# A change to a kernel

A Trainium2 kernel in Tile for eight cores. Each change is traced through the code before it is run; then its result is given, and at the end why.

## The reference

~~~python
import numpy as np
import jax
import jax.numpy as jnp
def _softmax(x, axis=-1):
    return jax.nn.softmax(x, axis=axis)
def _gelu(x):
    return jax.nn.gelu(x, approximate=True)
def _silu(x):
    return jax.nn.silu(x)
def _sigmoid(x):
    return jax.nn.sigmoid(x)
def _layernorm(x, axis=-1, eps=1e-05):
    m = jnp.mean(x, axis=axis, keepdims=True)
    v = jnp.var(x, axis=axis, keepdims=True)
    return (x - m) / jnp.sqrt(v + eps)
def _scatter_add(tgt, idx, src, axis=0):
    return tgt.at[idx].add(src)
def _segment_sum(src, seg, n):
    return jax.ops.segment_sum(src, seg, n)
kernel_name = 'mk_flamingo_gated_d1_seqx_r4_bcc993'
def setup_float32(seed: int=0):
    np.random.seed(seed)
    _w = jnp.asarray
    def _rec_inputs():
        import jax
        import jax.numpy as jnp
        _rk = jax.random.key(0)
        x = -0.000125 + 0.9999 * jax.random.normal(jax.random.fold_in(_rk, 1), (4, 512, 512), jnp.float32)
        _lenS = 512 - jax.random.randint(jax.random.fold_in(_rk, 7), (4,), 0, max(1, 512 // 4) + 1, jnp.int32)
        _lenS2 = 512 - jax.random.randint(jax.random.fold_in(_rk, 8), (4,), 0, max(1, 512 // 4) + 1, jnp.int32)
        fside_BxS2xS2_0 = -3.05549e-07 + 0.0199987 * jax.random.normal(jax.random.fold_in(_rk, 11), (4, 512, 512), jnp.float32)
        _ctx_1024P = jax.random.normal(jax.random.fold_in(_rk, 12), (4, 16, 256), jnp.float32)
        _ctx_1024c = jax.random.dirichlet(jax.random.fold_in(_rk, 512), 0.3 * jnp.ones((16,), jnp.float32), (4, 512))
        _ctx_1024t = jnp.einsum('bsk,bkd->bsd', _ctx_1024c, _ctx_1024P)
        _ctx_1024t = _ctx_1024t * jax.lax.rsqrt(jnp.mean(jnp.square(_ctx_1024t)) + 1e-12) * 0.953939
        ctx_1024 = 6.82029e-06 + 0.0200006 * (_ctx_1024t + 0.3 * jax.random.normal(jax.random.fold_in(_rk, 612), (4, 512, 256), jnp.float32))
        _g = jax.random.normal(jax.random.fold_in(_rk, 9001), (2, 1), jnp.float32)
        _g = jnp.sign(_g) * jnp.maximum(jnp.abs(_g), 1.0) + (_g == 0) * 1.0
        g_xattn = _g[0]
        g_ffn = _g[1]
        return (x, fside_BxS2xS2_0, ctx_1024, g_xattn, g_ffn)
    x, fside_BxS2xS2_0, ctx_1024, g_xattn, g_ffn = _rec_inputs()
    def _L0_xattn_setup():
        import jax, jax.numpy as jnp
        import numpy as np
        EPS = 1e-06
        QMAX = 127.0
        def _smooth_quant_linear(x, w):
            amax_x = jnp.max(jnp.abs(x), axis=0)
            amax_w = jnp.max(jnp.abs(w), axis=0)
            s = jnp.sqrt(jnp.maximum(amax_x, EPS) / jnp.maximum(amax_w, EPS))
            s = jnp.maximum(s, EPS)
            xs = x / s
            ws = w * s
            x_scale = jnp.maximum(jnp.max(jnp.abs(xs), axis=-1, keepdims=True), EPS) / QMAX
            w_scale = jnp.maximum(jnp.max(jnp.abs(ws), axis=-1, keepdims=True), EPS) / QMAX
            x_q = jnp.clip(jnp.round(xs / x_scale), -QMAX, QMAX)
            w_q = jnp.clip(jnp.round(ws / w_scale), -QMAX, QMAX)
            return x_q @ w_q.T * x_scale * w_scale.T
        def _expert_forward(xe, guw, dw):
            h = _smooth_quant_linear(xe, guw)
            gate, up = jnp.split(h, 2, axis=-1)
            a = jax.nn.silu(gate) * up
            return _smooth_quant_linear(a, dw)
        key = jax.random.key(0)
        k1, k2, k3 = jax.random.split(key, 3)
        E, T, D, I = (8, 512, 512, 256)
        x = jax.random.normal(k1, (E, T, D), dtype=jnp.float32)
        gate_up_weight = jax.random.normal(k2, (E, 2 * I, D), dtype=jnp.float32) * 0.02
        down_weight = jax.random.normal(k3, (E, D, I), dtype=jnp.float32) * 0.02
        return {'x': x, 'gate_up_weight': gate_up_weight, 'down_weight': down_weight}
    _L0_xattn_all = _L0_xattn_setup()
    _L0_xattn_in = {k: v for k, v in _L0_xattn_all.items() if k in ()}
    del _L0_xattn_all
    def _L0_ffn_setup():
        import jax, jax.numpy as jnp
        import numpy as np
        TOP_K = 2
        key = jax.random.key(0)
        ks = jax.random.split(key, 5)
        B, S, D, M, E = (4, 512, 512, 512, 8)
        x = jax.random.normal(ks[0], (B, S, D), dtype=jnp.float32)
        gate_kernel = jax.random.normal(ks[1], (D, E), dtype=jnp.float32) / np.sqrt(D)
        wi_0 = jax.random.normal(ks[2], (E, D, M), dtype=jnp.float32) / np.sqrt(D)
        wi_1 = jax.random.normal(ks[3], (E, D, M), dtype=jnp.float32) / np.sqrt(D)
        wo = jax.random.normal(ks[4], (E, M, D), dtype=jnp.float32) / np.sqrt(M)
        return {'x': x, 'gate_kernel': gate_kernel, 'wi_0': wi_0, 'wi_1': wi_1, 'wo': wo}
    _L0_ffn_all = _L0_ffn_setup()
    _L0_ffn_in = {k: v for k, v in _L0_ffn_all.items() if k in ('gate_kernel', 'wi_0', 'wi_1', 'wo')}
    del _L0_ffn_all
    return {'x': x, 'fside_BxS2xS2_0': fside_BxS2xS2_0, 'ctx_1024': ctx_1024, 'g_xattn': g_xattn, 'g_ffn': g_ffn, 'L0_ffn_gate_kernel': _L0_ffn_in['gate_kernel'], 'L0_ffn_wi_0': _L0_ffn_in['wi_0'], 'L0_ffn_wi_1': _L0_ffn_in['wi_1'], 'L0_ffn_wo': _L0_ffn_in['wo']}
def reference_float32(x, fside_BxS2xS2_0, ctx_1024, g_xattn, g_ffn, L0_ffn_gate_kernel, L0_ffn_wi_0, L0_ffn_wi_1, L0_ffn_wo):
    import jax
    import jax.numpy as jnp
    def _L0_xattn_ref(x, gate_up_weight, down_weight):
        import jax, jax.numpy as jnp
        import numpy as np
        EPS = 1e-06
        QMAX = 127.0
        def _smooth_quant_linear(x, w):
            amax_x = jnp.max(jnp.abs(x), axis=0)
            amax_w = jnp.max(jnp.abs(w), axis=0)
            s = jnp.sqrt(jnp.maximum(amax_x, EPS) / jnp.maximum(amax_w, EPS))
            s = jnp.maximum(s, EPS)
            xs = x / s
            ws = w * s
            x_scale = jnp.maximum(jnp.max(jnp.abs(xs), axis=-1, keepdims=True), EPS) / QMAX
            w_scale = jnp.maximum(jnp.max(jnp.abs(ws), axis=-1, keepdims=True), EPS) / QMAX
            x_q = jnp.clip(jnp.round(xs / x_scale), -QMAX, QMAX)
            w_q = jnp.clip(jnp.round(ws / w_scale), -QMAX, QMAX)
            return x_q @ w_q.T * x_scale * w_scale.T
        def _expert_forward(xe, guw, dw):
            h = _smooth_quant_linear(xe, guw)
            gate, up = jnp.split(h, 2, axis=-1)
            a = jax.nn.silu(gate) * up
            return _smooth_quant_linear(a, dw)
        return jax.vmap(_expert_forward)(x, gate_up_weight, down_weight)
    def _L0_ffn_ref(x, gate_kernel, wi_0, wi_1, wo):
        import jax, jax.numpy as jnp
        import numpy as np
        TOP_K = 2
        E = gate_kernel.shape[-1]
        gate_logits = jnp.einsum('bsd,de->bse', x, gate_kernel)
        top_k_weights, top_k_indices = jax.lax.top_k(gate_logits, TOP_K)
        top_k_weights = jax.nn.softmax(top_k_weights.astype(jnp.float32), axis=-1).astype(x.dtype)
        combine_w = jnp.sum(jax.nn.one_hot(top_k_indices, E, dtype=x.dtype) * top_k_weights[..., None], axis=-2)
        h0 = jnp.einsum('bsd,edm->bsem', x, wi_0)
        h1 = jnp.einsum('bsd,edm->bsem', x, wi_1)
        h = jax.nn.silu(h0) * h1 * combine_w[..., None]
        out = jnp.einsum('bsem,emd->bsd', h, wo)
        return out
    x = x + jnp.tanh(g_xattn[0]) * _L0_xattn_ref(_layernorm(x, axis=-1), fside_BxS2xS2_0, ctx_1024)
    x = x + jnp.tanh(g_ffn[0]) * _L0_ffn_ref(_layernorm(x, axis=-1), L0_ffn_gate_kernel, L0_ffn_wi_0, L0_ffn_wi_1, L0_ffn_wo)
    return x
_drawn_inputs = setup_float32
def setup_float32(seed=0):
    import zlib
    import numpy as np
    out = dict(_drawn_inputs(seed))
    spreads = {}
    factors = {}
    for name, (base, spread) in spreads.items():
        noise = np.random.default_rng([zlib.crc32(name.encode()), seed]).standard_normal(out[name].shape)
        drawn = base * np.exp(spread * noise) if base else spread * noise
        out[name] = jnp.asarray(drawn.astype(out[name].dtype))
    for name, factor in factors.items():
        out[name] = (out[name] * factor).astype(out[name].dtype)
    return out
def setup_inputs():
    return {k: jnp.asarray(v).astype(jnp.bfloat16) for k, v in setup_float32(0).items()}
def reference(**inputs):
    out = reference_float32(**{k: v.astype(jnp.float32) for k, v in inputs.items()})
    return jax.tree.map(lambda v: v.astype(jnp.bfloat16), out)
~~~

## The kernel

This version passes the check below. Lines that stand in the diff are not repeated here, as marked.

~~~python
import ml_dtypes
import numpy as np
import concourse.bass as bass
from concourse import mybir
from concourse.replica_groups import PhysicalAddress, get_dma_mask_from_physical, logical_to_physical_core_id
F32 = mybir.dt.float32
BF16 = mybir.dt.bfloat16
F16 = mybir.dt.float16
U32 = mybir.dt.uint32
ALU = mybir.AluOpType
AF = mybir.ActivationFunctionType
AX = mybir.AxisListType
EPS = 1e-6
# ... lines 14 to 28 stand in the diff
    nc = tc.nc
    out = outs[0]
    V, S, G, T = nc.vector, nc.scalar, nc.gpsimd, nc.tensor
    P = 128
    ident_np = np.eye(128, dtype=np.float32)
    upper_np = np.triu(np.ones((128, 128), dtype=np.float32), 1)
    iota_np = np.broadcast_to(np.arange(128, dtype=np.float32) - BIG, (128, 128))
    const_np = np.ascontiguousarray(np.concatenate([ident_np, upper_np, iota_np], axis=1).astype(ml_dtypes.bfloat16))
    const_dram = nc.inline_tensor(const_np, "consts")
    with (
        tc.sbuf_pool(name="w", bufs=1) as wp,
        tc.sbuf_pool(name="s", bufs=1) as sp,
        tc.sbuf_pool(name="t", bufs=2) as tp,
# ... lines 42 to 68 stand in the diff
        wload = []
# ... lines 70 to 75 stand in the diff
        phalf = sp.tile([P, 16], F32, name="phalf")
        G.memset(phalf[:, 0:8], 0.5)
        G.memset(phalf[:, 8:16], -0.5)
        magic_t = sp.tile([P, 2], F32, name="magic_t")
        G.memset(magic_t[:, 0:1], MAGIC)
        G.memset(magic_t[:, 1:2], -MAGIC)
# ... lines 82 to 117 stand in the diff
                    lo[:, 1, :].rearrange("p (k a) -> p k a", a=1).to_broadcast([P, nk, 128]),
# ... lines 119 to 271 stand in the diff
            st2 = small(12, "ln2_st")
            mv2 = sp.tile([P, 2, 2], F32, name="ln2_mv")
# ... lines 274 to 289 stand in the diff
                for c in range(4):
                    T.matmul(lg_ps[:, t, :], lhsT=xoT[:, t, c, :], rhs=gk_sb[:, c, :], start=(c == 0), stop=False)
                for c in range(4):
                    T.matmul(lg_ps[:, t, :], lhsT=dlT[:, t, c, :], rhs=gk_sb[:, c, :], start=False, stop=(c == 3))
                V.scalar_tensor_tensor(z[:, t, :], gneg[:], mv2[:, t, 0:1], lg_ps[:, t, :], op0=ALU.mult, op1=ALU.add)
                V.max(vmax[:, t, :], z[:, t, :])
                V.max_index(imax[:, t, :], vmax[:, t, :], z[:, t, :])
            ve2 = small(2, "ve2")
            V.tensor_scalar(ve2[:], mv2[:, :, 1], LN_EPS, None, op0=ALU.add)
            rstd2 = small(2, "rstd2")
            G.tensor_tensor(rstd2[:], ve2[:], phalf[:, 8:10], op=ALU.pow)
            nmr2 = small(2, "nmr2")
            V.scalar_tensor_tensor(nmr2[:], mv2[:, :, 0], -1.0, rstd2[:], op0=ALU.mult, op1=ALU.mult)
            xb = sp.tile([P, 2, 512], BF16, name="xb")
            for t in range(2):
                S.activation(xb[:, t, :], x1[:, t, :], AF.Identity, bias=nmr2[:, t:t + 1], scale=rstd2[:, t:t + 1])
            imf = sp.tile([P, 2, 2], F32, name="imf")
            V.tensor_copy(imf[:], imax[:, :, 0:2])
            oh = sp.tile([P, 2, 2, 8], F32, name="oh")
            for t in range(2):
                for k in range(2):
# ... lines 311 to 321 stand in the diff
            npen = sp.tile([P, 2, 8], F32, name="npen")
            V.tensor_scalar(npen[:], mask[:], BIG, -2.0 * BIG, op0=ALU.mult, op1=ALU.add)
            V.tensor_tensor(pos[:], npen[:], pos_ps[:], op=ALU.add)
            dv = small(2, "dv")
            V.tensor_tensor(dv[:], vmax[:, :, 1], vmax[:, :, 0], op=ALU.subtract)
            dr = small(2, "dr")
            V.tensor_tensor(dr[:], dv[:], rstd2[:], op=ALU.mult)
            th = small(2, "th")
            S.activation(th[:], dr[:], AF.Tanh, scale=0.5)
            cwt = sp.tile([P, 2, 2], F32, name="cwt")
            V.tensor_scalar(cwt[:, 0, :], th[:], -0.5, 0.5, op0=ALU.mult, op1=ALU.add)
            V.tensor_scalar(cwt[:, 1, :], th[:], 0.5, 0.5, op0=ALU.mult, op1=ALU.add)
            V.tensor_scalar(cwt[:], cwt[:], tg[:, 1:2], None, op0=ALU.mult)
            cw = sp.tile([P, 2, 8], F32, name="cw")
            for j in range(2):
                V.tensor_scalar(cw[:, j, :], oh[:, j, 0, :], cwt[:, 0, j:j + 1], None, op0=ALU.mult)
                V.scalar_tensor_tensor(cw[:, j, :], oh[:, j, 1, :], cwt[:, 1, j:j + 1], cw[:, j, :], op0=ALU.mult, op1=ALU.add)
            cmax = small(1, "cmax")
            V.tensor_reduce(cmax[:], cnt_ps[:], axis=AX.X, op=ALU.max)
            over = small(1, "over", U32)
            V.tensor_scalar(over[:], cmax[:], float(C), None, op0=ALU.is_gt)
        s1_pool.__exit__(None, None, None)
        cc_bufs = sp.tile([P, 2, 8, 512], BF16, name="every")
        y2 = [sp.tile([P, 512], BF16, name=f"y2_{k}") for k in range(2)]
        hhs, pTs = [], []
        with tc.psum_pool(name="ps2", bufs=1) as pp:
            for e in range(8):
                pe_ = tp.tile([P, 2, C], BF16, name="pe_", tag="pe_", bufs=3)
                for j in range(2):
                    V.tensor_scalar(pe_[:, j, :], iota_b[:, 0:C], pos[:, j, e:e + 1], None, op0=ALU.is_equal)
                xg_ps = pp.tile([P, 4, C], F32, name="xg_ps", tag="xg", bufs=2)
                for c in range(4):
                    for j in range(2):
                        T.matmul(xg_ps[:, c, :], lhsT=xb[:, j, c * 128:(c + 1) * 128], rhs=pe_[:, j, :], start=(j == 0), stop=(j == 1))
                xg = tp.tile([P, 4, C], BF16, name="xg", tag="xg", bufs=3)
                V.tensor_copy(xg[:], xg_ps[:])
                h0 = pp.tile([P, 4, C], F32, name="h0", tag="h0", bufs=2)
                for m in range(4):
                    for c in range(4):
                        T.matmul(h0[:, m, :], lhsT=wi0[e][:, c, m * 128:(m + 1) * 128], rhs=xg[:, c, :], start=(c == 0), stop=(c == 3))
                sg = tp.tile([P, 4, C], F32, name="sg2", tag="sg2", bufs=2)
                S.activation(sg[:], h0[:], AF.Silu)
                h1 = pp.tile([P, 4, C], F32, name="h1", tag="h1", bufs=2)
                for m in range(4):
                    for c in range(4):
                        T.matmul(h1[:, m, :], lhsT=wi1[e][:, c, m * 128:(m + 1) * 128], rhs=xg[:, c, :], start=(c == 0), stop=(c == 3))
                hh = sp.tile([P, 4, C], BF16, name=f"hh{e}")
                V.tensor_tensor(hh[:], sg[:], h1[:], op=ALU.mult)
                hhs.append(hh)
                pc_ = tp.tile([P, 2, C], BF16, name="pc_", tag="pc_", bufs=3)
                for j in range(2):
                    V.tensor_scalar(pc_[:, j, :], iota_b[:, 0:C], pos[:, j, e:e + 1], cw[:, j, e:e + 1], op0=ALU.is_equal, op1=ALU.mult)
                pT_ps = pp.tile([C, 256], BF16, name="pT_ps", tag="pT", bufs=1)
                for j in range(2):
                    T.transpose(pT_ps[:, j * 128:(j + 1) * 128], pc_[:, j, :], ident_b[:])
                pT = sp.tile([C, 256], BF16, name=f"pT{e}")
                S.copy(pT[:], pT_ps[:])
                pTs.append(pT)
        n_over = nc.values_load(over[0:1, 0:1], min_val=0, max_val=1)
        with tc.If(n_over > 0, preferred_fallthrough_block=False):
            with (
                tc.sbuf_pool(name="ov", bufs=1) as op_,
                tc.psum_pool(name="ps3", bufs=1) as pp,
                tc.For_i(0, 8) as e,
            ):
                wl = []
                for nm in ("wi0", "wi1", "wo"):
                    w_ = op_.tile([P, 4, 512], BF16, name="ov_" + nm)
                    nc.sync.dma_start(out=w_[:], in_=ins[keys[nm]][bass.ds(e, 1)].rearrange("a (c p) m -> p (a c) m", p=P))
                    wl.append(w_)
                psel = op_.tile([P, 2, 2], F32, name="psel")
                V.tensor_copy(psel[:, 0, :], pos[:, :, bass.ds(e, 1)].rearrange("p a b -> p (a b)"))
                V.tensor_copy(psel[:, 1, :], cw[:, :, bass.ds(e, 1)].rearrange("p a b -> p (a b)"))
                for base in (C, C + 128):
                    po = op_.tile([P, 2], F32, name=f"po{base}")
                    V.tensor_scalar(po[:], psel[:, 0, :], -float(base), None, op0=ALU.add)
                    pg = op_.tile([P, 2, 128], BF16, name=f"pg{base}")
                    pc = op_.tile([P, 2, 128], BF16, name=f"pc{base}")
                    for j in range(2):
                        V.tensor_scalar(pg[:, j, :], iota_f[:], po[:, j:j + 1], None, op0=ALU.is_equal)
                        V.tensor_scalar(pc[:, j, :], iota_f[:], po[:, j:j + 1], psel[:, 1, j:j + 1], op0=ALU.is_equal, op1=ALU.mult)
                    xg_ps = pp.tile([P, 4, 128], F32, name="oxg", tag="oxg", bufs=1)
                    for c in range(4):
                        for j in range(2):
                            T.matmul(xg_ps[:, c, :], lhsT=xb[:, j, c * 128:(c + 1) * 128], rhs=pg[:, j, :], start=(j == 0), stop=(j == 1))
                    xg = op_.tile([P, 4, 128], BF16, name=f"oxg{base}")
                    V.tensor_copy(xg[:], xg_ps[:])
                    hp = []
                    for i in range(2):
                        h_ = pp.tile([P, 4, 128], F32, name=f"oh{i}", tag=f"oh{i}", bufs=1)
                        for m in range(4):
                            for c in range(4):
                                T.matmul(h_[:, m, :], lhsT=wl[i][:, c, m * 128:(m + 1) * 128], rhs=xg[:, c, :], start=(c == 0), stop=(c == 3))
                        hp.append(h_)
                    sg = op_.tile([P, 4, 128], F32, name=f"osg{base}")
                    S.activation(sg[:], hp[0][:], AF.Silu)
                    hh = op_.tile([P, 4, 128], BF16, name=f"ohh{base}")
                    V.tensor_tensor(hh[:], sg[:], hp[1][:], op=ALU.mult)
                    yp = pp.tile([P, 512], F32, name="oyp", tag="oyp", bufs=1)
                    for m in range(4):
                        T.matmul(yp[:], lhsT=hh[:, m, :], rhs=wl[2][:, m, :], start=(m == 0), stop=(m == 3))
                    ys = op_.tile([P, 512], BF16, name=f"oys{base}")
                    S.copy(ys[:], yp[:])
                    pT_ps = pp.tile([P, 256], BF16, name="opT", tag="opT", bufs=1)
                    for j in range(2):
                        T.transpose(pT_ps[:, j * 128:(j + 1) * 128], pc[:, j, :], ident_b[:])
                    pT = op_.tile([P, 256], BF16, name=f"opT{base}")
                    S.copy(pT[:], pT_ps[:])
                    for j in range(2):
                        cb = pp.tile([P, 512], F32, name="ocb", tag="ocb", bufs=1)
                        T.matmul(cb[:], lhsT=pT[:, j * 128:(j + 1) * 128], rhs=ys[:], start=True, stop=True)
                        V.tensor_tensor(x1[:, j, :], cb[:], x1[:, j, :], op=ALU.add)
        ov = out.rearrange("b (h j p) (k d) -> k p (b h) j d", p=P, j=2, k=2)
        every = cc_bufs
        with (
            tc.psum_pool(name="ps4", bufs=1) as pp,
            tc.collective(replica_groups=[list(range(8))], shared_outs=[every[:]], sems=2) as cc,
        ):
            for k in range(2):
                comb = [pp.tile([P, 256], F32, name=f"comb{j}", tag=f"comb{j}", bufs=2) for j in range(2)]
                for e in range(8):
                    yp = pp.tile([C, 256], F32, name="yp", tag="yp", bufs=3)
                    for m in range(4):
                        T.matmul(yp[:], lhsT=hhs[e][:, m, :], rhs=wo[e][:, m, k * 256:(k + 1) * 256], start=(m == 0), stop=(m == 3))
                    ys = tp.tile([C, 256], BF16, name="ys", tag="ys", bufs=4)
                    if e % 2:
                        S.copy(ys[:], yp[:])
                    else:
                        V.tensor_copy(ys[:], yp[:])
                    for j in range(2):
                        T.matmul(comb[j][:], lhsT=pTs[e][:, j * 128:(j + 1) * 128], rhs=ys[:], start=(e == 0), stop=(e == 7))
                for j in range(2):
                    V.tensor_tensor(y2[k][:, j * 256:(j + 1) * 256], comb[j][:], x1[:, j, k * 256:(k + 1) * 256], op=ALU.add)
                for arm in tc.SwitchCoreId([mybir.EngineType.Pool, mybir.EngineType.SP], n=128):
                    rank = arm.logical % 8
                    base = arm.logical - rank
                    dst = PhysicalAddress.from_phys(logical_to_physical_core_id(base))
                    if rank:
                        m = get_dma_mask_from_physical(arm.pa.phys, dst.phys)
                        cc.remote_dma(every[:, k, rank, :], y2[k][:], remote_sem=cc.sems[k], pid=dst.pnc, routing_id=dst.rid, dma_engine_mask=m)
                    else:
                        tot = sum(get_dma_mask_from_physical(logical_to_physical_core_id(base + r), dst.phys).bit_count() for r in range(1, 8))
                        nc.sync.dma_start(out=ov[k, :, 0, :, :], in_=y2[k][:].rearrange("p (j d) -> p j d", j=2))
                        if k == 0:
                            cc.wait_entry_barrier(synchronizes=[every[:]])
                        cc.wait_inc(cc.sems[k], tot, acquire=[every[:, k, :, :]])
                        for r in range(1, 8):
                            nc.sync.dma_start(out=ov[k, :, r, :, :], in_=every[:, k, r, :].rearrange("p (j d) -> p j d", j=2))
~~~

## The check

Each version is built for the chip and then run in the instruction-level simulator with its race detector on. The run must end, and the outputs must be finite and agree with the reference within bounds. A version can fail by a data race, a semaphore race, a deadlock, NaN or inf, wrong values, a read of memory that it has not written, or a refusal by the build. The simulator fills memory that was never written with NaN and refuses most reads of bytes that still belong to an earlier tile. Tile gives a tile its slot at its first write; tiles of one tag take their slots in the order in which the code first writes them, while other ready work may be reordered; a deadlock over slots is found when the kernel is built.

## Change 1, to the kernel above

~~~diff
--- before.py
+++ after.py
@@ -14,15 +14,11 @@
 LN_EPS = 1e-5
 MAGIC = 1536.0
 C = 96
-EARLY = 12
+AHEAD = (2, 6, 8, 11)
 BIG = 256.0
 def input_shard_spec():
     ab = ("core_a", "core_b")
-    return {
-        "x": (ab, None, None),
-        "fside_BxS2xS2_0": (ab, None, None),
-        "ctx_1024": (ab, None, None),
-    }
+    return {k: (ab, "hbm", None) for k in ("x", "fside_BxS2xS2_0", "ctx_1024")}
 def phys_of(arm, r):
     return PhysicalAddress.from_phys(logical_to_physical_core_id(arm.logical - arm.logical % 8 + r))
 def kernel(tc, ins, outs):
@@ -42,27 +38,24 @@
     ):
         s1_pool = tc.sbuf_pool(name="s1", bufs=1)
         sq = s1_pool.__enter__()
-        half_act = nc.scalar.snap(nc.scalar.partition_id() % 2)
-        half = nc.sync.snap(nc.sync.partition_id() % 2)
+        nc.scalar.preload_act_table(AF.Silu)
         cst = sp.tile([P, 384], BF16, name="cst")
-        x_sb = sq.tile([P, 4, 512], BF16, name="x_sb")
-        fs_sb = sq.tile([P, 4, 512], BF16, name="fs_sb")
-        ctx_sb = sq.tile([P, 4, 256], BF16, name="ctx_sb")
         x_own = sq.tile([P, 2, 512], BF16, name="x_own")
+        fs_sb = sq.tile([P, 2, 512], BF16, name="fs_sb")
+        ctx_sb = sq.tile([P, 2, 256], BF16, name="ctx_sb")
         gk_sb = sp.tile([P, 4, 8], BF16, name="gk_sb")
         g_sb = sp.tile([P, 2], BF16, name="g_sb")
-        xv = ins["x"].rearrange("a t d -> (a t) d")
-        fv = ins["fside_BxS2xS2_0"].rearrange("a t d -> (a t) d")
-        nc.gpsimd.dma_start(out=cst[:], in_=const_dram[:, :])
+        xv = ins["x"].rearrange("a (j p) d -> p (a j) d", p=P)
         for k in range(2):
-            nc.sync.dma_start(out=x_sb[:, 2 * k:2 * k + 2, :], in_=xv[256 * k:256 * k + 256, :].rearrange("(j p) d -> p j d", p=P))
-        for k in range(2):
-            nc.sync.dma_start(out=fs_sb[:, 2 * k:2 * k + 2, :], in_=fv[256 * k:256 * k + 256, :].rearrange("(j p) d -> p j d", p=P))
+            nc.sync.dma_start(out=x_own[:, k, :], in_=xv[:, k, :])
+        nc.scalar.dma_start(out=cst[:], in_=const_dram[:, :])
+        nc.scalar.dma_start(out=fs_sb[:], in_=ins["fside_BxS2xS2_0"].rearrange("a (j p) d -> p (a j) d", p=P))
         nc.sync.dma_start(out=ctx_sb[:], in_=ins["ctx_1024"].rearrange("a (j p) d -> p (a j) d", p=P))
-        nc.sync.dma_start(out=x_own[:], in_=xv[bass.ds(half * 256, 256), :].rearrange("(j p) d -> p j d", p=P))
         nc.sync.dma_start(out=gk_sb[:], in_=ins["L0_ffn_gate_kernel"].rearrange("(c p) e -> p c e", p=P))
         nc.sync.dma_start(out=g_sb[:, 0:1], in_=ins["g_xattn"].rearrange("(a b) -> a b", a=1).to_broadcast([P, 1]))
         nc.sync.dma_start(out=g_sb[:, 1:2], in_=ins["g_ffn"].rearrange("(a b) -> a b", a=1).to_broadcast([P, 1]))
+        half_act = nc.scalar.snap(nc.scalar.partition_id() % 2)
+        half_dve = nc.vector.snap(nc.vector.partition_id() % 2)
         keys = {"wi0": "L0_ffn_wi_0", "wi1": "L0_ffn_wi_1", "wo": "L0_ffn_wo"}
         wts = {nm: [wp.tile([P, 4, 512], BF16, name=f"{nm}_{e}") for e in range(8)] for nm in keys}
         order = [(nm, e) for e in range(8) for nm in ("wi0", "wi1")] + [("wo", e) for e in range(8)]
@@ -70,6 +63,10 @@
         for nm, e in order:
             wload.append(nc.sync.dma_start(out=wts[nm][e][:], in_=ins[keys[nm]][e].rearrange("(c p) m -> p c m", p=P)))
         wi0, wi1, wo = wts["wi0"], wts["wi1"], wts["wo"]
+        def loads_after(inst, k):
+            end = AHEAD[k + 1] if k + 1 < len(AHEAD) else len(wload)
+            for w_ in wload[AHEAD[k]:end]:
+                tc.add_manual_dep(w_.ins, inst.ins.name, mybir.DependencyInfo(mybir.DependencyClass.Sync, mybir.DependencyReason.DATA), reason="the exchange goes first")
         ident_b = cst[:, 0:128]
         upper_b = cst[:, 128:256]
         iota_b = cst[:, 256:384]
@@ -82,36 +79,45 @@
         ones_b = sp.tile([P, P], BF16, name="ones_b")
         G.memset(ones_b[:], 1.0)
         ident_h = sp.tile([P, P], F16, name="ident_h")
-        G.tensor_copy(ident_h[:], ident_b)
         ident_f = sp.tile([P, P], F32, name="ident_f")
-        G.tensor_copy(ident_f[:], ident_b)
         iota_f = sp.tile([P, P], F32, name="iota_f")
-        G.tensor_copy(iota_f[:], iota_b)
         iota8 = sp.tile([P, 8], F32, name="iota8")
-        G.tensor_scalar(iota8[:], iota_b[:, 0:8], BIG, None, op0=ALU.add)
         tg = sp.tile([P, 2], F32, name="tg")
-        S.activation(tg[:], g_sb[:], AF.Tanh)
         def small(n, nm, dt=F32):
             return sp.tile([P, n], dt, name=nm)
-        with tc.psum_pool(name="ps1", bufs=1) as pp:
+        exr = sp.tile([P, 10], F32, name="exr")
+        amr = sp.tile([P, 2], F32, name="amr")
+        wbuf = sq.tile([P, 2, 514], F32, name="wbuf")
+        cbuf = sq.tile([P, 2, 512], F32, name="cbuf")
+        def send(cc, k, dst_of, src_of, count=16):
+            for arm in tc.SwitchCoreId([mybir.EngineType.Pool], n=128):
+                h = arm.logical % 2
+                dst = phys_of(arm, (arm.logical % 8) ^ 1)
+                m = get_dma_mask_from_physical(arm.pa.phys, dst.phys)
+                cc.remote_dma(dst_of(h), src_of(h), remote_sem=cc.sems[k], pid=dst.pnc, routing_id=dst.rid, dma_engine_mask=m)
+        with (
+            tc.psum_pool(name="ps1", bufs=1) as pp,
+            tc.collective(replica_groups=[list(range(8))], shared_outs=[exr[:], amr[:], wbuf[:], cbuf[:]], sems=4, stream="pair") as cc,
+        ):
+            def bank(shape, dt, nm, tag):
+                return pp.tile(shape, dt, name=nm, tag=tag, bufs=4 if tag == "a" else 3)
             def smooth(ax, rw, nk, nm):
-                ra = sp.tile([P, 2, nk], F32, name="ra_" + nm)
-                for h in range(2):
-                    V.tensor_tensor(ra[:, h, :], ax[:], rw[:], op=ALU.mult)
+                ra = small(nk, "ra_" + nm)
+                V.tensor_tensor(ra[:], ax, rw, op=ALU.mult)
                 si = sp.tile([P, 2, nk], F32, name="si_" + nm)
-                ex = phalf[:].rearrange("p (h k) -> p h k", h=2)[:, :, 0:nk]
-                G.tensor_tensor(si[:], ra[:], ex, op=ALU.pow)
+                G.tensor_tensor(si[:, 0, :], ra[:], phalf[:, 0:nk], op=ALU.pow)
                 V.tensor_scalar(si[:, 0, :], si[:, 0, :], EPS, None, op0=ALU.max)
-                V.tensor_scalar(si[:, 1, :], si[:, 1, :], 1.0 / EPS, None, op0=ALU.min)
+                V.reciprocal(si[:, 1, :], si[:, 0, :])
                 hi = sp.tile([P, 2, nk], BF16, name="hi_" + nm)
-                V.tensor_copy(hi[:], si[:])
                 lo = sp.tile([P, 2, nk], F32, name="lo_" + nm)
-                V.tensor_tensor(lo[:], si[:], hi[:], op=ALU.subtract)
                 dg = sq.tile([P, 2, 2, nk, 128], BF16, name="dg_" + nm)
                 for c in range(nk):
                     V.tensor_scalar(dg[:, 0, 0, c, :], ident_b, si[:, 0, c:c + 1], None, op0=ALU.mult)
+                    S.activation(dg[:, 1, 0, c, :], ident_b, AF.Copy, scale=si[:, 1, c:c + 1])
+                V.tensor_copy(hi[:], si[:])
+                V.tensor_tensor(lo[:], si[:], hi[:], op=ALU.subtract)
+                for c in range(nk):
                     V.tensor_scalar(dg[:, 0, 1, c, :], ident_b, lo[:, 0, c:c + 1], None, op0=ALU.mult)
-                    S.activation(dg[:, 1, 0, c, :], ident_b, AF.Copy, scale=si[:, 1, c:c + 1])
                 G.tensor_tensor(
                     dg[:, 1, 1, :, :],
                     ident_b.rearrange("p (a n) -> p a n", a=1).to_broadcast([P, nk, 128]),
@@ -119,153 +125,149 @@
                     op=ALU.mult,
                 )
                 return dg
-            def quant_pair(srcT, off, dg, which, nk, qT, sc, col, evac, nm):
+            def quant(srcT, off, nt, dg, which, nk, sc, dst, evac, nm):
                 n = nk * 128
-                big = nk == 4
-                y = pp.tile([P, 2, n], F32, name="y_" + nm, tag="big" if big else "one", bufs=2 if big else 3)
-                for t in range(2):
+                y = bank([P, nt, n], F32, "y_" + nm, "a")
+                for t in range(nt):
+                    o = off + t * 128
                     for c in range(nk):
                         for h in range(2):
-                            T.matmul(y[:, t, c * 128:(c + 1) * 128], lhsT=srcT[:, c, off + t * 128:off + t * 128 + 128],
+                            T.matmul(y[:, t, c * 128:(c + 1) * 128], lhsT=srcT[:, c, o:o + 128],
                                      rhs=dg[:, which, h, c, :], start=(h == 0), stop=(h == 1))
-                rm = small(2, "rm_" + nm)
+                rm = small(nt, "rm_" + nm)
                 V.tensor_reduce(rm[:], y[:], axis=AX.X, op=ALU.max, apply_absolute_value=True)
-                V.tensor_scalar(sc[:, col:col + 2], rm[:], EPS, 1.0 / 127.0, op0=ALU.max, op1=ALU.mult)
-                r = small(2, "r_" + nm)
-                V.reciprocal(r[:], sc[:, col:col + 2])
-                q = tp.tile([P, 2, n], F16, name="q_" + nm, tag="q", bufs=2)
-                pt = pp.tile([P, nk, 2, 128], F16, name="qt_" + nm, tag="one", bufs=3)
-                for t in range(2):
+                V.tensor_scalar(sc, rm[:], EPS, 1.0 / 127.0, op0=ALU.max, op1=ALU.mult)
+                r = small(nt, "r_" + nm)
+                V.reciprocal(r[:], sc)
+                q = tp.tile([P, nt, n], F16, name="q_" + nm, tag="q", bufs=3)
+                pt = bank([P, nk, nt, 128], F16, "qt_" + nm, "b")
+                for t in range(nt):
                     S.activation(q[:, t, :], y[:, t, :], AF.Identity, bias=magic_t[:, 0:1], scale=r[:, t:t + 1])
                     for c in range(nk):
                         T.transpose(pt[:, c, t, :], q[:, t, c * 128:(c + 1) * 128], ident_h[:])
-                dst = qT[:, :, off:off + 256].rearrange("p c (t n) -> p c t n", t=2)
                 if evac == "act":
-                    S.activation(dst, pt[:], AF.Identity, bias=magic_t[:, 1:2])
-                else:
-                    V.tensor_scalar(dst, pt[:], -MAGIC, 127.0, op0=ALU.add, op1=ALU.min)
-            def bcast_row(cols, nk, dst):
-                ps = pp.tile([P, nk * 128], F32, name="bc", tag="one", bufs=3)
-                for c in range(nk):
-                    T.matmul(ps[:, c * 128:(c + 1) * 128], lhsT=cols[:, c:c + 1].to_broadcast([P, P]), rhs=ident_f[:], start=True, stop=True)
-                S.copy(dst, ps[:])
-            st = small(24, "ln1_st")
-            mv = sp.tile([P, 4, 2], F32, name="ln1_mv")
-            ve = small(4, "ln1_ve")
-            rstd = small(4, "ln1_rstd")
-            nmr = small(4, "ln1_nmr")
-            for k in range(2):
-                for j in (2 * k, 2 * k + 1):
-                    V.bn_stats(st[:, j * 6:(j + 1) * 6], x_sb[:, j, :])
-                    V.bn_aggr(mv[:, j, :], st[:, j * 6:(j + 1) * 6])
-                sl = slice(2 * k, 2 * k + 2)
-                V.tensor_scalar(ve[:, sl], mv[:, sl, 1], LN_EPS, None, op0=ALU.add)
-                G.tensor_tensor(rstd[:, sl], ve[:, sl], phalf[:, 8:10], op=ALU.pow)
-                V.scalar_tensor_tensor(nmr[:, sl], mv[:, sl, 0], -1.0, rstd[:, sl], op0=ALU.mult, op1=ALU.mult)
-            xn = sq.tile([P, 4, 512], BF16, name="xn")
-            tx = pp.tile([P, 4, 512], BF16, name="tx", tag="big", bufs=2)
-            axp = sp.tile([P, 2, 4], F32, name="axp")
-            for k in range(2):
-                for j in (2 * k, 2 * k + 1):
-                    if k == 0:
-                        S.activation(xn[:, j, :], x_sb[:, j, :], AF.Identity, bias=nmr[:, j:j + 1], scale=rstd[:, j:j + 1])
-                    else:
-                        V.tensor_scalar(xn[:, j, :], x_sb[:, j, :], mv[:, j, 0:1], rstd[:, j:j + 1], op0=ALU.subtract, op1=ALU.mult)
-                    for c in range(4):
-                        T.transpose(tx[:, c, j * 128:(j + 1) * 128], xn[:, j, c * 128:(c + 1) * 128], ident_b)
-                V.tensor_reduce(axp[:, k, :], tx[:, :, k * 256:k * 256 + 256], axis=AX.X, op=ALU.max, apply_absolute_value=True)
-            tw = pp.tile([P, 4, 512], BF16, name="tw", tag="big", bufs=2)
-            for j in range(4):
+                    return S.activation(dst, pt[:], AF.Identity, bias=magic_t[:, 1:2])
+                return V.tensor_scalar(dst, pt[:], -MAGIC, 127.0, op0=ALU.add, op1=ALU.min)
+            st = small(12, "ln1_st")
+            mv = sp.tile([P, 2, 2], F32, name="ln1_mv")
+            ve = small(2, "ln1_ve")
+            rstd = small(2, "ln1_rstd")
+            for j in range(2):
+                V.bn_stats(st[:, j * 6:(j + 1) * 6], x_own[:, j, :])
+                V.bn_aggr(mv[:, j, :], st[:, j * 6:(j + 1) * 6])
+            V.tensor_scalar(ve[:], mv[:, :, 1], LN_EPS, None, op0=ALU.add)
+            G.tensor_tensor(rstd[:], ve[:], phalf[:, 8:10], op=ALU.pow)
+            xn = sq.tile([P, 2, 512], BF16, name="xn")
+            tx = bank([P, 4, 256], BF16, "tx", "a")
+            ex = small(10, "ex")
+            for j in range(2):
+                V.tensor_scalar(xn[:, j, :], x_own[:, j, :], mv[:, j, 0:1], rstd[:, j:j + 1], op0=ALU.subtract, op1=ALU.mult)
+                for c in range(4):
+                    T.transpose(tx[:, c, j * 128:(j + 1) * 128], xn[:, j, c * 128:(c + 1) * 128], ident_b)
+            tw = bank([P, 4, 256], BF16, "tw", "a")
+            for j in range(2):
                 for c in range(4):
                     T.transpose(tw[:, c, j * 128:(j + 1) * 128], fs_sb[:, j, c * 128:(c + 1) * 128], ident_b)
-            aw1 = small(4, "aw1")
-            V.tensor_reduce(aw1[:], tw[:], axis=AX.X, op=ALU.max, apply_absolute_value=True)
-            V.tensor_scalar(aw1[:], aw1[:], EPS, None, op0=ALU.max)
-            rw1 = small(4, "rw1")
-            V.reciprocal(rw1[:], aw1[:])
-            fsT = sq.tile([P, 4, 512], BF16, name="fsT")
-            for c in range(4):
-                S.copy(fsT[:, c, :], tw[:, c, :])
-            ax1 = small(4, "ax1")
-            V.scalar_tensor_tensor(ax1[:], axp[:, 0, :], EPS, axp[:, 1, :], op0=ALU.max, op1=ALU.max)
-            xnT = sq.tile([P, 4, 256], BF16, name="xnT")
-            S.copy(xnT[:], tx[:, :, bass.ds(half_act * 256, 256)])
-            dg1 = smooth(ax1, rw1, 4, "l1")
-            tcx = pp.tile([P, 2, 512], BF16, name="tcx", tag="one", bufs=3)
-            for j in range(4):
+            fsT = sq.tile([P, 4, 256], BF16, name="fsT")
+            S.copy(fsT[:], tw[:])
+            tcx = bank([P, 2, 256], BF16, "tcx", "a")
+            for j in range(2):
                 for c in range(2):
                     T.transpose(tcx[:, c, j * 128:(j + 1) * 128], ctx_sb[:, j, c * 128:(c + 1) * 128], ident_b)
-            ctxT = sq.tile([P, 2, 512], BF16, name="ctxT")
+            ctxT = sq.tile([P, 2, 256], BF16, name="ctxT")
             S.copy(ctxT[:], tcx[:])
+            V.tensor_reduce(ex[:, 4:8], tw[:], axis=AX.X, op=ALU.max, apply_absolute_value=True)
+            V.tensor_reduce(ex[:, 8:10], tcx[:], axis=AX.X, op=ALU.max, apply_absolute_value=True)
+            ex_i = V.tensor_reduce(ex[:, 0:4], tx[:], axis=AX.X, op=ALU.max, apply_absolute_value=True)
+            xnT = sq.tile([P, 4, 256], BF16, name="xnT")
+            S.copy(xnT[:], tx[:])
+            loads_after(ex_i, 0)
+            send(cc, 0, lambda h: exr[:], lambda h: ex[:])
+            cc.wait_inc(cc.sems[0], 16, acquire=[exr[:]])
+            G.tensor_copy(ident_h[:], ident_b)
+            G.tensor_copy(ident_f[:], ident_b)
+            G.tensor_copy(iota_f[:], iota_b)
+            G.tensor_scalar(iota8[:], iota_b[:, 0:8], BIG, None, op0=ALU.add)
+            S.activation(tg[:], g_sb[:], AF.Tanh)
+            mx = small(10, "mx")
+            V.scalar_tensor_tensor(mx[:], ex[:], EPS, exr[:], op0=ALU.max, op1=ALU.max)
+            rw = small(6, "rw")
+            V.reciprocal(rw[:], mx[:, 4:10])
+            dg1 = smooth(mx[:, 0:4], rw[:, 0:4], 4, "l1")
             xqT = sq.tile([P, 4, 256], BF16, name="xqT")
-            wqT = sq.tile([P, 4, 512], BF16, name="wqT")
             xsc = small(2, "xsc")
-            wsc = small(4, "wsc")
-            quant_pair(xnT, 0, dg1, 1, 4, xqT, xsc, 0, "dve", "x1")
-            quant_pair(fsT, 0, dg1, 0, 4, wqT, wsc, 0, "dve", "w1a")
+            wsc = small(2, "wsc")
+            wslot = wbuf[:, bass.ds(half_dve, 1), 0:512].bitcast(BF16).rearrange("p a (c t n) -> p (a c) t n", c=4, t=2)
+            for t in range(2):
+                wq_i = quant(fsT, t * 128, 1, dg1, 0, 4, wsc[:, t:t + 1], wslot[:, :, t:t + 1, :], "dve", f"w1_{t}")
+            V.tensor_copy(wbuf[:, bass.ds(half_dve, 1), 512:514].rearrange("p a n -> p (a n)"), wsc[:])
+            loads_after(wq_i, 1)
+            send(cc, 1, lambda h: wbuf[:, h, :], lambda h: wbuf[:, h, :])
+            cc.wait_inc(cc.sems[1], 16, acquire=[wbuf[:]])
+            for t in range(2):
+                quant(xnT, t * 128, 1, dg1, 1, 4, xsc[:, t:t + 1], xqT[:, :, t * 128:(t + 1) * 128].rearrange("p c (t n) -> p c t n", t=1), "dve", f"x1_{t}")
+            xr_ps = bank([P, 256], F32, "xr_ps", "b")
+            for t in range(2):
+                T.matmul(xr_ps[:, t * 128:(t + 1) * 128], lhsT=xsc[:, t:t + 1].to_broadcast([P, P]), rhs=ident_f[:], start=True, stop=True)
             xrow = sq.tile([P, 256], F32, name="xrow")
-            bcast_row(xsc, 2, xrow[:])
-            quant_pair(fsT, 256, dg1, 0, 4, wqT, wsc, 2, "dve", "w1b")
-            aw2 = small(2, "aw2")
-            V.tensor_reduce(aw2[:], ctxT[:], axis=AX.X, op=ALU.max, apply_absolute_value=True)
-            V.tensor_scalar(aw2[:], aw2[:], EPS, None, op0=ALU.max)
-            rw2 = small(2, "rw2")
-            V.reciprocal(rw2[:], aw2[:])
+            S.copy(xrow[:], xr_ps[:])
+            wq = [wbuf[:, g, 0:512].bitcast(BF16) for g in range(2)]
             hp = []
             for g in range(2):
-                ps = pp.tile([P, 2, 256], F32, name=f"mm1_{g}", tag="one", bufs=3)
+                ps = bank([P, 2, 256], F32, f"mm1_{g}", "a")
                 for i in range(2):
-                    o = (2 * g + i) * 128
                     for c in range(4):
-                        T.matmul(ps[:, i, :], lhsT=wqT[:, c, o:o + 128], rhs=xqT[:, c, :], start=(c == 0), stop=(c == 3))
+                        o = c * 256 + i * 128
+                        T.matmul(ps[:, i, :], lhsT=wq[g][:, o:o + 128], rhs=xqT[:, c, :], start=(c == 0), stop=(c == 3))
                 hp.append(ps)
             hg = sq.tile([P, 2, 256], F32, name="hg")
             sg = sq.tile([P, 2, 256], F32, name="sg")
             hu = sq.tile([P, 2, 256], F32, name="hu")
             aT = sq.tile([P, 2, 256], BF16, name="aT")
             am = small(2, "am")
+            ws = [wbuf[:, g, 512:514] for g in range(2)]
             for i in range(2):
-                V.scalar_tensor_tensor(hg[:, i, :], hp[0][:, i, :], wsc[:, i:i + 1], xrow[:], op0=ALU.mult, op1=ALU.mult)
+                V.scalar_tensor_tensor(hg[:, i, :], hp[0][:, i, :], ws[0][:, i:i + 1], xrow[:], op0=ALU.mult, op1=ALU.mult)
                 S.activation(sg[:, i, :], hg[:, i, :], AF.Silu)
             for i in range(2):
-                V.scalar_tensor_tensor(hu[:, i, :], hp[1][:, i, :], wsc[:, 2 + i:3 + i], xrow[:], op0=ALU.mult, op1=ALU.mult)
+                V.scalar_tensor_tensor(hu[:, i, :], hp[1][:, i, :], ws[1][:, i:i + 1], xrow[:], op0=ALU.mult, op1=ALU.mult)
             V.tensor_tensor(aT[:], hu[:], sg[:], op=ALU.mult)
             am_i = V.tensor_reduce(am[:], aT[:], axis=AX.X, op=ALU.max, apply_absolute_value=True)
-            for w_ in wload[EARLY:]:
-                tc.add_manual_dep(w_.ins, am_i.ins.name, mybir.DependencyInfo(mybir.DependencyClass.Sync, mybir.DependencyReason.DATA), reason="exchange first")
-            amr = small(2, "amr")
-            with tc.collective(replica_groups=[list(range(8))], shared_outs=[amr[:]], sems=1, stream="pair") as cc:
-                for arm in tc.SwitchCoreId([mybir.EngineType.Pool], n=128):
-                    dst = phys_of(arm, (arm.logical % 8) ^ 1)
-                    m = get_dma_mask_from_physical(arm.pa.phys, dst.phys)
-                    cc.remote_dma(amr[:], am[:], remote_sem=cc.sems[0], pid=dst.pnc, routing_id=dst.rid, dma_engine_mask=m)
-                cc.wait_inc(cc.sems[0], 16, acquire=[amr[:]])
+            loads_after(am_i, 2)
+            send(cc, 2, lambda h: amr[:], lambda h: am[:])
+            cc.wait_inc(cc.sems[2], 16, acquire=[amr[:]])
             lg_ps = pp.tile([P, 2, 8], F32, name="lg_ps", tag="lg", bufs=1)
-            txo = pp.tile([P, 2, 4, 128], BF16, name="txo", tag="one", bufs=3)
+            txo = bank([P, 2, 4, 128], BF16, "txo", "b")
             for t in range(2):
                 for c in range(4):
                     T.transpose(txo[:, t, c, :], x_own[:, t, c * 128:(c + 1) * 128], ident_b)
             xoT = sq.tile([P, 2, 4, 128], BF16, name="xoT")
             S.copy(xoT[:], txo[:])
-            gs_ps = pp.tile([P, 8], F32, name="gs_ps", tag="one", bufs=3)
+            gs_ps = bank([P, 8], F32, "gs_ps", "b")
             for c in range(4):
                 T.matmul(gs_ps[:], lhsT=ones_b[:], rhs=gk_sb[:, c, :], start=(c == 0), stop=(c == 3))
             gneg = small(8, "gneg")
             S.mul(gneg[:], gs_ps[:], -1.0)
             ax2 = small(2, "ax2")
             V.scalar_tensor_tensor(ax2[:], am[:], EPS, amr[:], op0=ALU.max, op1=ALU.max)
-            dg2 = smooth(ax2, rw2, 2, "l2")
+            dg2 = smooth(ax2[:], rw[:, 4:6], 2, "l2")
             aqT = sq.tile([P, 2, 256], BF16, name="aqT")
-            cqT = sq.tile([P, 2, 512], BF16, name="cqT")
             asc = small(2, "asc")
-            csc = small(4, "csc")
-            quant_pair(ctxT, 0, dg2, 0, 2, cqT, csc, 0, "dve", "w2a")
-            quant_pair(ctxT, 256, dg2, 0, 2, cqT, csc, 2, "act", "w2b")
-            quant_pair(aT, 0, dg2, 1, 2, aqT, asc, 0, "dve", "x2")
-            cscg = small(4, "cscg")
+            csc = small(2, "csc")
+            cscg = small(2, "cscg")
+            cslot = cbuf[:, bass.ds(half_dve, 1), 0:256].bitcast(BF16).rearrange("p a (c t n) -> p (a c) t n", c=2, t=2)
+            cq_i = quant(ctxT, 0, 2, dg2, 0, 2, csc[:], cslot, "dve", "w2")
             V.tensor_scalar(cscg[:], csc[:], tg[:, 0:1], None, op0=ALU.mult)
-            crow = sq.tile([P, 512], F32, name="crow")
-            bcast_row(cscg, 4, crow[:])
+            cr_ps = bank([P, 256], F32, "cr_ps", "b")
+            for t in range(2):
+                T.matmul(cr_ps[:, t * 128:(t + 1) * 128], lhsT=cscg[:, t:t + 1].to_broadcast([P, P]), rhs=ident_f[:], start=True, stop=True)
+            S.copy(cbuf[:, bass.ds(half_act, 1), 256:512].rearrange("p a n -> p (a n)"), cr_ps[:])
+            loads_after(cq_i, 3)
+            send(cc, 3, lambda h: cbuf[:, h, :], lambda h: cbuf[:, h, :])
+            cc.wait_inc(cc.sems[3], 16, acquire=[cbuf[:]])
+            quant(aT, 0, 2, dg2, 1, 2, asc[:], aqT[:].rearrange("p c (t n) -> p c t n", t=2), "dve", "x2")
+            crow = cbuf[:, :, 256:512]
+            cq = [cbuf[:, h, 0:256].bitcast(BF16) for h in range(2)]
             x1 = sp.tile([P, 2, 512], F32, name="x1")
             dl = sq.tile([P, 2, 512], BF16, name="dl")
             dlT = sq.tile([P, 2, 4, 128], BF16, name="dlT")
@@ -274,16 +276,16 @@
             z = sp.tile([P, 2, 8], F32, name="z")
             vmax = sp.tile([P, 2, 8], F32, name="vmax")
             imax = sp.tile([P, 2, 8], U32, name="imax")
-            lgs = []
-            for t in range(2):
-                ps = pp.tile([P, 512], F32, name="mm2", tag="big", bufs=2)
-                for c in range(2):
-                    T.matmul(ps[:], lhsT=aqT[:, c, t * 128:(t + 1) * 128], rhs=cqT[:, c, :], start=(c == 0), stop=(c == 1))
-                V.scalar_tensor_tensor(dl[:, t, :], ps[:], asc[:, t:t + 1], crow[:], op0=ALU.mult, op1=ALU.mult)
+            for t in range(2):
+                ps = bank([P, 2, 256], F32, "mm2", "a")
+                for h in range(2):
+                    for c in range(2):
+                        T.matmul(ps[:, h, :], lhsT=aqT[:, c, t * 128:(t + 1) * 128], rhs=cq[h][:, c * 256:(c + 1) * 256], start=(c == 0), stop=(c == 1))
+                V.scalar_tensor_tensor(dl[:, t, :].rearrange("p (h n) -> p h n", h=2), ps[:], asc[:, t:t + 1], crow, op0=ALU.mult, op1=ALU.mult)
                 V.tensor_tensor(x1[:, t, :], dl[:, t, :], x_own[:, t, :], op=ALU.add)
                 V.bn_stats(st2[:, t * 6:(t + 1) * 6], x1[:, t, :])
                 V.bn_aggr(mv2[:, t, :], st2[:, t * 6:(t + 1) * 6])
-                tdl = pp.tile([P, 4, 128], BF16, name="tdl", tag="one", bufs=3)
+                tdl = bank([P, 4, 128], BF16, "tdl", "b")
                 for c in range(4):
                     T.transpose(tdl[:, c, :], dl[:, t, c * 128:(c + 1) * 128], ident_b)
                 S.copy(dlT[:, t, :, :], tdl[:])
@@ -311,11 +313,11 @@
                     V.tensor_scalar(oh[:, t, k, :], iota8[:], imf[:, t, k:k + 1], None, op0=ALU.is_equal)
             mask = sp.tile([P, 2, 8], BF16, name="mask")
             V.tensor_tensor(mask[:], oh[:, :, 0, :], oh[:, :, 1, :], op=ALU.add)
-            pos_ps = pp.tile([P, 2, 8], F32, name="pos_ps", tag="one", bufs=3)
+            pos_ps = pp.tile([P, 2, 8], F32, name="pos_ps", tag="b", bufs=3)
             T.matmul(pos_ps[:, 0, :], lhsT=upper_b, rhs=mask[:, 0, :], start=True, stop=True)
             T.matmul(pos_ps[:, 1, :], lhsT=ones_b[:], rhs=mask[:, 0, :], start=True, stop=False)
             T.matmul(pos_ps[:, 1, :], lhsT=upper_b, rhs=mask[:, 1, :], start=False, stop=True)
-            cnt_ps = pp.tile([P, 8], F32, name="cnt_ps", tag="one", bufs=3)
+            cnt_ps = pp.tile([P, 8], F32, name="cnt_ps", tag="b", bufs=3)
             T.matmul(cnt_ps[:], lhsT=ones_b[:], rhs=mask[:, 0, :], start=True, stop=False)
             T.matmul(cnt_ps[:], lhsT=ones_b[:], rhs=mask[:, 1, :], start=False, stop=True)
             pos = sp.tile([P, 2, 8], F32, name="pos")
~~~

### Trace

1. The hunks in order.
 - Header: `EARLY` becomes `AHEAD = (2, 6, 8, 11)`, and all three inputs are also split by "hbm" on axis 1.
 - Loads: 256 rows of x, fside and ctx per core. `cst` and `fs_sb` move to the scalar queue, and `half_dve` is new.
 - `loads_after`: weight loads are tied to four instructions.
 - Setup: four Pool/ACT constants move later. `exr`, `amr`, `wbuf` and `cbuf` are shared outputs of one collective with four semaphores.
 - `smooth` and `quant` are rewritten. PSUM tags become "a" (4), "b" (3) and "lg" (1).
 - Main stage: four pair exchanges. `mm2` is split by h. `pos_ps` and `cnt_ps` take tag "b".

2. Input shapes. x is (4,512,512). Four `ab` groups times two halves give [1,256,512] per core. `"a (j p) d -> p (a j) d"` then has a=1, j=2, matching `x_own` [P,2,512]. fside gives [P,2,512] and ctx [P,2,256]. The halves must follow core parity. The code uses `partition_id() % 2` and `arm.logical % 2`, the parity the old kernel used to cut its own rows; the axis name fits it. `out` keeps its form.

3. Do the load dependencies form a cycle? k=0 ties loads 2..5 to `ex_i`, k=1 ties 6..7 to `wq_i`, k=2 ties 8..10 to `am_i`, and k=3 ties 11..23 to `cq_i`. All 24 are covered, with 0 and 1 free. On SP, `x_own`, `ctx_sb`, `gk_sb` and `g_sb` come before the weights. `cst` and `fs_sb` are on ACT's queue. No producer of the four instructions sits behind a held load, so SP can stall without holding them.

4. Exchange 0. `ex[:, 4:8]`, `[8:10]` and `[0:4]` are written by three reductions, so all ten columns exist before the send reads `ex[:]`. The peer's data lands in `exr`, and `cc.wait_inc(cc.sems[0], 16, acquire=[exr[:]])` precedes `mx`. Columns 0:4 are x maxima, 4:8 fside and 8:10 ctx. `rw` inverts 4:10 after the EPS floor. `smooth` uses `rw[:, 0:4]` and later `rw[:, 4:6]`, which are columns 8:10 of `mx`: correct.

5. Could Pool lock up? Its order is rstd, send 0, wait 0, constants, pow and `dg` for l1, send 1, wait 1, send 2, wait 2, pow and `dg` for l2, send 3, wait 3. Each core sends k before waiting for k. `ident_h` is written after wait 0 and first needed by the l1 quant transposes, which also need `mx`. Send 1 needs `wq_i`, which depends only on earlier Pool work. Send 2 needs `am`, which needs wait 1. No cycle. Each semaphore has one peer increment of 16 and one wait, so no different increment can meet a wait.

6. `wbuf`: is anything read before it is written, or hit by two writers? A core with h=1 writes slot 1 through `half_dve`: 512 words of bf16 pairs and two scales in 512:514. It sends `wbuf[:, 1, :]` to the peer's slot 1, while the peer fills slot 0 here. Local and remote writes are on different bytes, and entry to the collective precedes remote traffic. 512 F32 words are 1024 bf16 elements, viewed c=4, t=2, n=128. For t=0 the destination is [P,4,1,128], the shape of `pt` [P,4,1,128]. The reader takes o = c*256 + i*128; for c=3, i=1 that is 896..1023, the last block. The slot start is 514*4 = 2056 bytes, a multiple of both element sizes, as the Trainium skill's SBUF page requires. Reads of both slots come after the acquire of `wbuf[:]`.

7. The scales: `wsc[:, t]` is the scale of row t*128+p of this half. `hg` uses `ws[0]` for gate and `hu` uses `ws[1]` for up. Since half 0 of 2I=512 rows is gate, the split is correct.

8. `cbuf`: words 0:256 hold 512 bf16 codes with c=2, t=2; words 256:512 hold the row of `cscg`. DVE writes the first part with `half_dve`, ACT the second with `half_act`; each register belongs to its writing engine. Send 3 reads a static slot that overlaps both dynamic writes, so it depends on both. `cq[h][:, c*256:(c+1)*256]` gives 256 columns of output half h; `crow` [P,2,256] matches `ps` [P,2,256] and `dl` viewed by h. `tg` is written before use.

9. PSUM space: 4+3+1 = 8 banks. Largest tiles: `y` 1*512*4 = 2048, or 2*256*4 = 2048; `tx`, `tw` 4*256*2 = 2048; `mm1`, `mm2` 2048; `txo` 2048. Each fits one bank. `pt` is 1024.

10. Slots of tag "a" in first-write order: tx, tw, tcx, w1_0 fill four; then w1_1, x1_0, x1_1, mm1_0, mm1_1, each taking a slot that has come free. Then w2, x2, mm2, mm2. Every holder's reads come earlier in code. Tag "b": qt_w1_0, qt_w1_1, qt_x1_0, qt_x1_1, xr_ps, txo, gs_ps, qt_w2, cr_ps, qt_x2, tdl twice, then pos and cnt. In code order only the last two are live together, so two at most. No slot cycle.

11. Accumulation groups: in `mm2`, h=0 closes before h=1 starts in the same bank. The PSUM page says a start clears bits, not data, so the finished half stays. In `mm1`, i=0 likewise closes first. Two engines reading one bank (`tx` by DVE and ACT) are serialised by bank tracking.

12. `smooth`: s = (ax*rw)^0.5, floored at EPS, and its reciprocal replaces pow -0.5 with a cap; the same value. `hi` and `lo` are written before `lo` is used. No operand on Pool lies in PSUM.

13. Memory reuse: `wbuf` and `cbuf` sit in "s1", whose exit follows the collective's exit, and all remote arrivals were waited for. The outgoing reads are recorded accesses that the release depends on. Space shrinks: `x_sb`, `wqT`, `cqT`, `crow`, `xn`, `fsT` removed or halved outweigh 4112+4096 bytes.

14. The riskiest new access is the local dynamic write into a shared buffer that the peer also fills. Disjoint slots and `acquire=[wbuf[:]]` close it. What remains is whether the builder accepts the bitcast of a register-offset slice and the new table preload, which no line contradicts. The forecast is a pass.

Verdict before the run: it passes the check (chance of passing: 76 in 100).

### Result

The version passed the check.

## Why change 1 passed

A near version produced NaN or inf:

~~~text
concourse.bass_interp.WorkerFailure: Worker process crashed during simulation: 3 (exit code 1), 6 (exit code 1), 7 (exit code 1), 8 (exit code 1)
Worker 3 raised bass_rust.NonfiniteError: wbuf_188 has 1 nan elements, 0.0007599708171206226%
(The other workers' errors are in this exception's `raised`, and on stderr.)
~~~

From that version to this one (the hunks that bear on the fault; 4 others are left out):

~~~diff
--- before.py
+++ after.py
@@ -88,6 +88,6 @@
         exr = sp.tile([P, 10], F32, name="exr")
         amr = sp.tile([P, 2], F32, name="amr")
-        wbuf = sq.tile([P, 2, 1028], BF16, name="wbuf")
-        cbuf = sq.tile([P, 2, 1024], BF16, name="cbuf")
+        wbuf = sq.tile([P, 2, 514], F32, name="wbuf")
+        cbuf = sq.tile([P, 2, 512], F32, name="cbuf")
         def send(cc, k, dst_of, src_of, count=16):
             for arm in tc.SwitchCoreId([mybir.EngineType.Pool], n=128):
@@ -198,8 +198,8 @@
             xsc = small(2, "xsc")
             wsc = small(2, "wsc")
-            wslot = wbuf[:, bass.ds(half_dve, 1), 0:1024].rearrange("p a (c t n) -> p (a c) t n", c=4, t=2)
+            wslot = wbuf[:, bass.ds(half_dve, 1), 0:512].bitcast(BF16).rearrange("p a (c t n) -> p (a c) t n", c=4, t=2)
             for t in range(2):
                 wq_i = quant(fsT, t * 128, 1, dg1, 0, 4, wsc[:, t:t + 1], wslot[:, :, t:t + 1, :], "dve", f"w1_{t}")
-            V.tensor_copy(wbuf[:, bass.ds(half_dve, 1), 1024:1028].bitcast(F32).rearrange("p a n -> p (a n)"), wsc[:])
+            V.tensor_copy(wbuf[:, bass.ds(half_dve, 1), 512:514].rearrange("p a n -> p (a n)"), wsc[:])
             loads_after(wq_i, 1)
             send(cc, 1, lambda h: wbuf[:, h, :], lambda h: wbuf[:, h, :])
@@ -225,5 +226,5 @@
             aT = sq.tile([P, 2, 256], BF16, name="aT")
             am = small(2, "am")
-            ws = [wbuf[:, g, 1024:1028].bitcast(F32) for g in range(2)]
+            ws = [wbuf[:, g, 512:514] for g in range(2)]
             for i in range(2):
                 V.scalar_tensor_tensor(hg[:, i, :], hp[0][:, i, :], ws[0][:, i:i + 1], xrow[:], op0=ALU.mult, op1=ALU.mult)
@@ -261,10 +262,11 @@
             for t in range(2):
                 T.matmul(cr_ps[:, t * 128:(t + 1) * 128], lhsT=cscg[:, t:t + 1].to_broadcast([P, P]), rhs=ident_f[:], start=True, stop=True)
-            S.copy(cbuf[:, bass.ds(half_act, 1), 512:1024].bitcast(F32).rearrange("p a n -> p (a n)"), cr_ps[:])
+            S.copy(cbuf[:, bass.ds(half_act, 1), 256:512].rearrange("p a n -> p (a n)"), cr_ps[:])
             loads_after(cq_i, 3)
             send(cc, 3, lambda h: cbuf[:, h, :], lambda h: cbuf[:, h, :])
             cc.wait_inc(cc.sems[3], 16, acquire=[cbuf[:]])
             quant(aT, 0, 2, dg2, 1, 2, asc[:], aqT[:].rearrange("p c (t n) -> p c t n", t=2), "dve", "x2")
-            crow = cbuf[:, :, 512:1024].bitcast(F32)
+            crow = cbuf[:, :, 256:512]
+            cq = [cbuf[:, h, 0:256].bitcast(BF16) for h in range(2)]
             x1 = sp.tile([P, 2, 512], F32, name="x1")
             dl = sq.tile([P, 2, 512], BF16, name="dl")
~~~

The place most easily broken is the mixed contents of `wbuf`: bf16 codes and fp32 scales share one buffer, which `cc.remote_dma` sends as a whole slot. This version declares `wbuf = sq.tile([P, 2, 514], F32, name="wbuf")`, stores the scales unconverted in `512:514`, and views the codes through `.bitcast(BF16)`.

The near version declared `[P, 2, 1028], BF16` and wrote the scales through `1024:1028].bitcast(F32)`. Read as bf16, the low half of an ordinary fp32 scale can have an all-ones exponent and a nonzero fraction, which is NaN.

The message fits: 1 NaN at 0.00076% is 1 in 131584 = 128 × 1028, one slot counted as bf16. The access is not named; the count makes the sent slot `wbuf[:, h, :]` likely. The message states no rule. Its element count implies that the simulator's finite check took the slot as bf16, the dtype of the view `wbuf[:, h, :]`, which has no bitcast and so keeps the tile's dtype.

With F32 the scales are finite. Each code pair is finite too, because its upper half is an integer of small magnitude in bf16, whose exponent is not all ones. `cbuf` had the same layout for its fp32 row, and `[P, 2, 512], F32` protects it alike; no run shows a failure there.

A plain DMA copy with no cast should move the bytes unchanged, so the near version's NaN would likely not matter on a chip (not run).

The trace in hindsight. The forecast was right, but no step asked how the mixed slot reads in the dtype of the view that the send reads, the point the near version broke on. Steps 6 and 8 settle who writes and reads the bytes, not that.

Step 5 is false twice. "send 0, wait 0" puts waits in Pool's order; by default `cc.wait_inc` executes nothing and holds no engine itself; later accesses of `acquire=` wait. `wq_i` "depends only on earlier Pool work" is also wrong: it needs `mx`, hence the peer's `exr`, and work on TensorE, ScalarE and VectorE.

Step 6's "entry to the collective precedes remote traffic" was a guess. Step 14's doubts about the bitcast and the table preload are settled by the pass. Step 1 miscounts: five constants move later, four on Pool (`ident_h`, `ident_f`, `iota_f`, `iota8`) and `tg` on ACT.

To carry over. When one buffer carries two dtypes through a DMA, check that every word is finite in the dtype of each view through which it is read, which is the tile's declared dtype only without a bitcast: fp32 bits read through a bf16 view can be NaN, while small bf16 integers paired and read through an fp32 view stay finite.
